# A change to a kernel

A Trainium2 kernel in raw Bass. Each change is traced through the code before it is run; then its result is given, and at the end why.

## The inputs

From the reference program:

~~~python
kernel_name = 'mk_flamingo_gated_d1_seqx_r8_a310d7'
~~~

The reference program's inputs, by name, type and shape:

~~~text
x: float32 [64, 64, 128]
ctx_1024: float32 [64, 64, 128]
g_xattn: float32 [1]
g_ffn: float32 [1]
L0_xattn_Wq: float32 [1024, 128]
L0_xattn_Wk: float32 [1024, 128]
L0_xattn_Wv: float32 [1024, 128]
L0_xattn_Wu: float32 [128, 1024]
L0_xattn_bu: float32 [128]
L0_xattn_qn_w: float32 [64]
L0_xattn_qn_b: float32 [64]
L0_xattn_kn_w: float32 [64]
L0_xattn_kn_b: float32 [64]
L0_ffn_Wg: float32 [128, 8]
L0_ffn_W1: float32 [8, 128, 512]
L0_ffn_b1: float32 [8, 512]
L0_ffn_W2: float32 [8, 512, 128]
L0_ffn_b2: float32 [8, 128]
L0_ffn_Ws1: float32 [128, 512]
L0_ffn_bs1: float32 [512]
L0_ffn_Ws2: float32 [512, 128]
L0_ffn_bs2: float32 [128]
~~~

## The kernel

This version passes the check below. Parts that the changes do not touch are left out, as marked.

~~~python
import concourse.bass as bass
from concourse import mybir
from contextlib import ExitStack
F32 = mybir.dt.float32
F32R = mybir.dt.float32r
BF16 = mybir.dt.bfloat16
I32 = mybir.dt.int32
U32 = mybir.dt.uint32
ALU = mybir.AluOpType
ACT = mybir.ActivationFunctionType
AX = mybir.AxisListType
P = 128
B, S, D = 64, 64, 128
HEADS, HD = 16, 64
INNER = HEADS * HD
TOKENS = B * S
TILES = TOKENS // P
PAIRS = HEADS // 2
E, FF = 8, 512
NX = E + 1
CH = FF // P
GT = 4
GROUPS = TILES // GT
GN = GT * P
ROW = D + 1
REGION = TOKENS + P
SPARE = 8
NT = 72
LN_EPS = 1e-5
TOPK_EPS = 1e-9
SHARED = 0.1
def flamingo_block(nc, x, ctx, g_xattn, g_ffn, wqT, wkT, wvT, wuT, bu, qn_w, qn_b, kn_w, kn_b,
# ... lines 33 to 36 left out
    with ExitStack() as stack:
        def sb(name, shape, dt=F32):
            return stack.enter_context(nc.sbuf_tensor(name, shape, dt))
        def bank(name):
            return stack.enter_context(nc.psum_tensor(name, [P, 512], F32))
        def sem(name):
            return stack.enter_context(nc.semaphore(name))
# ... lines 44 to 90 left out
        BC = E * (FF + D) // P
# ... lines 92 to 131 left out
        before = sb("before", [P, P], BF16)
# ... lines 133 to 174 left out
            sem(n) for n in ("f_rank", "f_slot", "f_sent", "h_done", "act_ready", "fy_done", "f_x2"))
        ffw_ready, bias_in, bias_prep, bias_ready, gp_const, pad_ready, run0 = (
            sem(n) for n in ("ffw_ready", "bias_in", "bias_prep", "bias_ready", "gp_const", "pad_ready", "run0"))
        sc_step, sched_ready, padded = sem("sc_step"), sem("sched_ready"), sem("padded")
        r_in = [sem(f"r_in{k}") for k in range(4)]
        r_t, r_hi, r_lo, r_ix, r_h, r_act, r_ta, r_aT, r_y, r_yb = (
            sem(n) for n in ("r_t", "r_hi", "r_lo", "r_ix", "r_h", "r_act", "r_ta", "r_aT", "r_y", "r_yb"))
        r_sent = [sem(f"r_sent{k}") for k in range(4)]
        o_in, o_a, o_b = [[sem("o_in0"), sem("o_in1")], sem("o_a"), sem("o_b")]
        o_stored = sem("o_stored")
        routed = nc.dram_tensor("routed", [E * REGION + SPARE * P, ROW], F32, kind="Internal").ap()
        bias1 = nc.dram_tensor("bias1", [3, E * FF], BF16, kind="Internal").ap()
        bias2 = nc.dram_tensor("bias2", [3, E * D], BF16, kind="Internal").ap()
        results = nc.dram_tensor("results", [2 * TOKENS + 2 * E * P, D], F32, kind="Internal").ap()
        block = stack.enter_context(nc.Block())
        STEADY = range(2, TILES - 2)
        def steps(eng, step):
            for s in range(-2, STEADY.start):
                step(s, s % 2, s)
            with eng.Fori(0, len(STEADY) // 2) as i:
                for half in range(2):
                    step(2 * i + (STEADY.start + half), half, STEADY.start)
            for s in range(STEADY.stop, TILES + 1):
                step(s, s % 2, s)
        def wait_apart(eng, semaphore, value, *more):
            waits = [(semaphore, value), *more]
            for _, count in waits:
                if not isinstance(count, int):
                    eng.compute_val(count)
            eng.wait_ge(ident_ready, 1)
            for which, count in waits:
                eng.wait_ge(which, count)
        def has(s):
            return 0 <= s < TILES
        def groups(eng, group):
            group(0, 0, False)
            with eng.Fori(0, GROUPS // 2 - 1) as i:
                for half in range(2):
                    group(2 * i + (1 + half), 1 - half, False)
            group(GROUPS - 1, (GROUPS - 1) % 2, True)
        ROUTED = range(4, NT - 4)
        def row_steps(eng, step):
            for n in range(-2, ROUTED.start):
                step(n, n % 4, n)
            with eng.Fori(0, len(ROUTED) // 4) as i:
                for u in range(4):
                    step(4 * i + (ROUTED.start + u), (ROUTED.start + u) % 4, ROUTED.start)
            for n in range(ROUTED.stop, NT + 1):
                step(n, n % 4, n)
        def tile_of_sched(what, n):
            return sched_i[0:1, what, n:n + 1] if isinstance(n, int) else sched_i[0:1, what, bass.ds(n, 1)]
        def is_row_tile(n):
            return 0 <= n < NT
        def tile_of(a, t):
            return a[:, t, :] if isinstance(t, int) else a[:, bass.ds(t, 1), :].rearrange("p a d -> p (a d)")
        @block.sync
        def _(sp):
            for c in range(4):
                n = TILES // 4
                sp.dma_start(x_res[:, c * n:(c + 1) * n, :], x_v[:, c * n:(c + 1) * n, :]).then_inc(x_in, 16)
                if c == 0:
                    for t in range(2):
                        sp.dma_start(c_in[:, t, :], ctx_v[:, t, :]).then_inc(c_loaded[t], 16)
                    for n_, w in enumerate((wqT, wkT, wvT)):
                        sp.dma_start(w_raw[:, n_, :], w).then_inc(wq_in, 16)
            sp.dma_start(wu_sb[:, :, :], wuT.rearrange("(c p) n -> p c n", p=P)).then_inc(wu_in, 16)
            sp.dma_start(wg_raw[:, :], wg).then_inc(ffw_in, 16)
            sp.dma_start(w1_raw[:, 0:E, :], w1.rearrange("e h f -> h e f")).then_inc(ffw_in, 16)
            sp.dma_start(w1_raw[:, E, :], ws1).then_inc(ffw_in, 16)
            sp.dma_start(w2_sb[:, 0:E, :, :].rearrange("p e c n -> p (e c) n"),
                         w2.rearrange("e f h -> (e f) h").rearrange("(k p) n -> p k n", p=P)).then_inc(ffw_in, 16)
            sp.dma_start(w2_sb[:, E, :, :], ws2.rearrange("(c p) n -> p c n", p=P)).then_inc(ffw_in, 16)
            sp.dma_start(bs1_sb[:, :], bs1).then_inc(ffw_in, 16)
            with sp.Fori(0, TILES // 2 - 1) as i:
                for half in range(2):
                    sp.compute_val(2 * i + (half + 2))
                    wait_apart(sp, xt_done, 2 * i + (half + 1))
                    sp.dma_start(c_in[:, half, :], ctx_v[:, bass.ds(2 * i + (half + 2), 1), :].rearrange("p a d -> p (a d)")
                                 ).then_inc(c_loaded[half], 16)
            sp.wait_ge(sched_ready, 1)
            sp.wait_ge(pad_ready, 2)
            for e in range(E):
                count = sp.value_load(cnt_i[0:1, e:e + 1], min_val=0, max_val=TOKENS)
                sp.dma_start(routed[bass.ds(count + e * REGION, P), :], pad[:, e, :]).then_inc(padded, 16)
            sp.dma_start(routed[E * REGION:E * REGION + SPARE * P, :].rearrange("(k p) n -> p k n", p=P), pad[:, E:2 * E, :]).then_inc(padded, 16)
            sp.wait_ge(padded, 16 * (E + 1))
            sp.wait_ge(f_sent, 16 * 2 * GT * GROUPS)
            def step(n, q, k):
                if is_row_tile(k + 2):
                    row = sp.value_load(tile_of_sched(1, n + 2), min_val=0, max_val=E * REGION + SPARE * P - P)
                    if k + 2 >= 4:
                        sp.wait_ge(r_t, n - 1)
                        sp.wait_ge(r_ix, n - 1)
                    b4 = (q + 2) % 4
                    sp.dma_start(xs_in[:, b4, :], routed[bass.ds(row, P), :]).then_inc(r_in[b4], 16)
            row_steps(sp, step)
            for k in range(4):
                sp.wait_ge(r_sent[k], 16 * (NT // 4))
            res_v = results[0:2 * TOKENS, :].rearrange("(c t p) d -> p c t d", c=2, p=P)
            for g in range(GROUPS):
                if g >= 2:
                    sp.wait_ge(o_b, GT * (g - 1))
                for c in range(2):
                    sp.dma_start(y_in[:, g % 2, c, :, :], res_v[:, c, GT * g:GT * g + GT, :]).then_inc(o_in[g % 2], 16)
            sp.wait_ge(o_stored, 16 * GROUPS)
        @block.scalar
        def _(sc):
            for n, src in enumerate((g_xattn, g_ffn)):
                sc.dma_start(gates[:, n:n + 1], src.rearrange("(a n) -> a n", a=1).partition_broadcast(P).rearrange("p a n -> p (a n)")).then_inc(const_in, 16)
            sc.dma_start(bu_b[:, :], bu.rearrange("(a n) -> a n", a=1).partition_broadcast(P).rearrange("p a n -> p (a n)")).then_inc(const_in, 16)
            for n, src in enumerate((qn_w, qn_b, kn_w, kn_b)):
                for h in range(2):
                    sc.dma_start(lnw[h * HD:(h + 1) * HD, n:n + 1], src.rearrange("(p a) -> p a", a=1)).then_inc(const_in, 16)
            sc.dma_start(tgbs2[:, :], bs2.rearrange("(a n) -> a n", a=1).partition_broadcast(P).rearrange("p a n -> p (a n)")).then_inc(const_in, 16)
            sc.wait_ge(const_in, 12 * 16)
            nc.scalar.activation(tg[:, :], gates[:, :], ACT.Tanh).then_inc(tanh_ready, 1)
            def step(s, par, k):
                if has(k):
                    for j in range(2):
                        sc.wait_ge(qt_done, 2 * s + (j + 1))
                        nc.scalar.activation(qk_T[:, 0, 4 * j:4 * j + 4, :].rearrange("p a n -> p (a n)"), ps[6 + j][:, :],
                                             ACT.Identity, bias=lnw[:, 1:2], scale=lnw[:, 0:1]).then_inc(qT_ready, 1)
                if has(k + 1):
                    if k + 1 >= 1:
                        sc.wait_ge(ss_ready, 2 * s + 2)
                    for j in range(4):
                        sc.wait_ge(proj_done, 4 * s + (5 + j))
                        nc.scalar.activation(sq[:, j // 2, (j % 2) * 512:(j % 2) * 512 + 512], ps[j][:, :],
                                             ACT.Square, scale=HD ** -0.5).then_inc(sq_ready, 1)
                if has(k):
                    if k >= 2:
                        sc.wait_ge(o_done, 2 * s - 2)
                    for j in range(2):
                        sc.wait_ge(v_done, 2 * s + (j + 1))
                        nc.scalar.activation(v_sb[:, par, j * 512:(j + 1) * 512], ps[4 + j][:, :], ACT.Copy).then_inc(v_ready, 1)
                if has(k - 1):
                    sc.wait_ge(pt_done, 2 * s - 1)
                    nc.scalar.activation(prob_T[:, 0:4, :].rearrange("p a n -> p (a n)"), ps[6][:, :], ACT.Copy).then_inc(pt0_ready, 1)
                if has(k):
                    sc.wait_ge(sub_ready, 2 * s + 2)
                    p_all = prob[:, :, :, :].rearrange("p a b n -> p (a b n)")
                    nc.scalar.activation(p_all, p_all, ACT.Exp, scale=HD ** -0.5).then_inc(exp_ready, 1)
                if has(k - 1):
                    if k >= 2:
                        sc.wait_ge(y_done, s - 1)
                    for j in range(2):
                        sc.wait_ge(o_done, 2 * s + (j - 1))
                        nc.scalar.activation(o_T[:, :, j, :], ps[6 + j][:, :].rearrange("p (a n) -> p a n", a=PAIRS),
                                             ACT.Copy).then_inc(o_ready, 1)
                if has(k + 2):
                    sc.wait_ge(xt_done, s + 3)
                    nc.scalar.activation(xc_hi[:, par, :, :].rearrange("p a n -> p (a n)"), ps[6][:, 0:256], ACT.Copy).then_inc(xhi_ready, 1)
            steps(sc, step)
            def group(g, par, last):
                sc.wait_ge(f_t, g + 1)
                nc.scalar.activation(gT_hi, ps[6][:, :], ACT.Copy).then_inc(f_hi, 1)
                sc.wait_ge(f_dve, 15 * g + 2)
                nc.scalar.activation(gp, gp, ACT.Exp).then_inc(f_exp, 1)
                for c in range(CH):
                    sc.wait_ge(h_done, CH * g + (c + 1))
                    nc.scalar.activation(act[:, c, :], ps[c][:, :], ACT.Silu, bias=bs1_sb[:, c:c + 1]).then_inc(act_ready, 1)
            groups(sc, group)
            def row_step(n, q, k):
                par = q % 2
                if is_row_tile(k + 2):
                    if k >= 0:
                        sc.wait_ge(r_h, n + 1)
                    sc.wait_ge(r_t, n + 3)
                    nc.scalar.activation(xs_hi[:, par, :], ps[6 + par][:, 0:P], ACT.Copy).then_inc(r_hi, 1)
                if is_row_tile(k + 1):
                    if k + 1 >= 2:
                        sc.wait_ge(r_ta, n)
                    sc.wait_ge(r_h, n + 2)
                    nc.scalar.activation(hid[:, 1 - par, :], ps[1 - par][:, :], ACT.Silu).then_inc(r_act, 1)
                if is_row_tile(k - 1):
                    b4 = (q - 1) % 4
                    sc.wait_ge(r_y, n)
                    if k - 1 >= 4:
                        sc.wait_ge(r_sent[b4], 4 * (n - 1 - b4) if isinstance(n, int) else 4 * (n - (1 + b4)))
                    nc.scalar.activation(yb[:, b4, :], ps[4 + (1 - par)][:, 0:D], ACT.Copy).then_inc(r_yb, 1)
            row_steps(sc, row_step)
            for g in range(GROUPS):
                sc.wait_ge(o_b, GT * (g + 1))
                sc.dma_start(out_v[:, GT * g:GT * (g + 1), :], x_res[:, GT * g:GT * (g + 1), :]).then_inc(o_stored, 16)
        @block.gpsimd
        def _(gp_):
            nc.gpsimd.memset(ident[:, :], 0.0).then_inc(ones_ready, 1)
            gp_.wait_ge(ones_ready, 1)
            nc.gpsimd.affine_select(out=ident[:, :], in_=ident[:, :], compare_op=ALU.not_equal, fill=1.0,
                                    base=0, pattern=[[-1, P]], channel_multiplier=1).then_inc(ident_ready, 1)
            nc.gpsimd.memset(expo[:, :, :], -0.5).then_inc(expo_ready, 1)
            nc.gpsimd.memset(eps[:, :, :], LN_EPS).then_inc(expo_ready, 1)
            nc.gpsimd.iota(iot_i[:, :], pattern=[[1, E]], base=0, channel_multiplier=0).then_inc(expo_ready, 1)
            nc.gpsimd.iota(ebase_i[:, :], pattern=[[REGION, E]], base=0, channel_multiplier=0).then_inc(expo_ready, 1)
            nc.gpsimd.iota(tok_i[:, :, :], pattern=[[TOKENS, 2], [P, TILES]], base=0, channel_multiplier=1).then_inc(expo_ready, 1)
            nc.gpsimd.iota(i32s[:, 0:NT], pattern=[[1, NT]], base=0, channel_multiplier=0).then_inc(expo_ready, 1)
            nc.gpsimd.iota(i32s[:, 128:160], pattern=[[P, 32]], base=0, channel_multiplier=0).then_inc(expo_ready, 1)
            nc.gpsimd.iota(i32s[:, 200:200 + 2 * E], pattern=[[P, 2 * E]], base=2 * TOKENS, channel_multiplier=1).then_inc(expo_ready, 1)
            nc.gpsimd.memset(ones_b[:, :], 1.0).then_inc(expo_ready, 1)
            nc.gpsimd.memset(before[:, :], 1.0).then_inc(expo_ready, 1)
            gp_.wait_ge(expo_ready, 10)
            nc.gpsimd.tensor_copy(iot[:, :], iot_i[:, :]).then_inc(gp_const, 1)
            nc.gpsimd.tensor_copy(ebase[:, :], ebase_i[:, :]).then_inc(gp_const, 1)
            nc.gpsimd.tensor_copy(tile_n[:, :], i32s[:, 0:NT]).then_inc(gp_const, 1)
# ... lines 379 to 400 left out
            for n in range(3):
                at = slice(32 * n, 32 * n + 1)
                gp_.dma_start(b1_parts[at, :, :].rearrange("p e n -> p (e n)"), bias1[n:n + 1, :]).then_inc(bias_ready, 16)
                gp_.dma_start(b2_parts[at, :, :].rearrange("p e n -> p (e n)"), bias2[n:n + 1, :]).then_inc(bias_ready, 16)
            def step(s, par, k):
                if has(k + 2):
                    gp_.wait_ge(mv_ready, s + 3)
                    nc.gpsimd.tensor_tensor(xv_eps[:, :], mv[:, 1:2], eps[:, 0, 0:1], ALU.add).then_inc(xve_ready, 1)
                    gp_.wait_ge(xve_ready, s + 3)
                    nc.gpsimd.tensor_tensor(x_rstd[:, :], xv_eps[:, :], expo[:, 0, 0:1], ALU.pow).then_inc(xrs_ready, 1)
                if has(k + 1):
                    for n in range(2):
                        gp_.wait_ge(ss_ready, 2 * s + (3 + n))
                        nc.gpsimd.tensor_tensor(var_eps[:, n, :], ss[:, n, :], eps[:, n, :], ALU.add).then_inc(ve_ready, 1)
                        gp_.wait_ge(ve_ready, 2 * s + (3 + n))
                        nc.gpsimd.tensor_tensor(rstd[:, n, :], var_eps[:, n, :], expo[:, n, :], ALU.pow).then_inc(rstd_ready, 1)
                if has(k):
                    gp_.wait_ge(rinv_ready, s + 1)
                    pv = prob[:, :, :, :].rearrange("p a b n -> p (a b) n")
                    nc.gpsimd.tensor_tensor(pv, pv, rinv[:, :].unsqueeze(2).to_broadcast([P, 2 * PAIRS, S]), ALU.mult).then_inc(p_ready, 1)
            steps(gp_, step)
            gp_.wait_ge(ffw_in, 6 * 16)
            nc.gpsimd.tensor_copy(w1_hi[:, :, :], w1_raw[:, :, :]).then_inc(ffw_ready, 1)
            nc.gpsimd.tensor_copy(wg_hi[:, :], wg_raw[:, :]).then_inc(ffw_ready, 1)
            gp_.wait_ge(ffw_ready, 2)
            nc.gpsimd.tensor_tensor(w1_lo[:, :, :], w1_raw[:, :, :], w1_hi[:, :, :].bitcast(F32), ALU.subtract).then_inc(ffw_ready, 1)
            nc.gpsimd.tensor_tensor(wg_lo[:, :], wg_raw[:, :], wg_hi[:, :].bitcast(F32), ALU.subtract).then_inc(ffw_ready, 1)
            def norm2(g):
                gp_.wait_ge(f_mv, GT * g + GT)
                nc.gpsimd.tensor_tensor(gve[:, :], gmv[:, :, 1], eps[:, 0, 0:GT], ALU.add).then_inc(f_ve, 1)
                gp_.wait_ge(f_ve, g + 1)
                nc.gpsimd.tensor_tensor(grs[:, :], gve[:, :], expo[:, 0, 0:GT], ALU.pow).then_inc(f_rs, 1)
            def group(g, par, last):
                if not last:
                    norm2(g + 1)
                wait_apart(gp_, f_slot, g + 1, (f_row, 2 * g + 2))
                for c in range(2):
                    for j in range(GT):
                        gp_.indirect_dma_start(out=routed[:, :], out_offset=bass.IndirectOffsetOnAxis(ap=slot[:, par, c, j:j + 1], axis=0),
                                               in_=rows[:, par, c, j, :], in_offset=None).then_inc(f_sent, 16)
            gp_.wait_ge(y_done, TILES)
            nc.gpsimd.memset(pad[:, :, :], 0.0).then_inc(pad_ready, 1)
            gp_.wait_ge(pad_ready, 1)
            nc.gpsimd.tensor_copy(pad[:, :, D].bitcast(I32), i32s[:, 200:200 + 2 * E]).then_inc(pad_ready, 1)
            norm2(0)
            groups(gp_, group)
            def row_step(n, q, k):
                if is_row_tile(k - 1):
                    b4 = (q - 1) % 4
                    wait_apart(gp_, r_yb, n)
                    gp_.indirect_dma_start(out=results[:, :], out_offset=bass.IndirectOffsetOnAxis(ap=xs_ix[:, b4:b4 + 1], axis=0),
                                           in_=yb[:, b4, :], in_offset=None).then_inc(r_sent[b4], 16)
            row_steps(gp_, row_step)
        @block.vector
        def _(ve):
            ve.wait_ge(wq_in, 48)
            for n in range(2):
                nc.vector.tensor_reduce(w_mean[:, n, :], w_raw[:, n, :].rearrange("p (h d) -> p h d", h=HEADS), AX.X, ALU.add).then_inc(wprep, 1)
            ve.wait_ge(wprep, 2)
            nc.vector.tensor_scalar(w_mean[:, :, :], w_mean[:, :, :], 1.0 / HD, None, ALU.mult).then_inc(wprep, 1)
            ve.wait_ge(wprep, 3)
            for n in range(2):
                wv_ = w_raw[:, n, :].rearrange("p (h d) -> p h d", h=HEADS)
                nc.vector.tensor_tensor(wv_, wv_, w_mean[:, n, :].unsqueeze(2).to_broadcast([P, HEADS, HD]), ALU.subtract).then_inc(wprep, 1)
            ve.wait_ge(wprep, 5)
            nc.vector.tensor_copy(w_hi[:, :, :], w_raw[:, :, :]).then_inc(wprep, 1)
            ve.wait_ge(wprep, 6)
            nc.vector.tensor_tensor(w_lo[:, :, :], w_raw[:, :, :], w_hi[:, :, :].bitcast(F32), ALU.subtract).then_inc(w_ready, 1)
            ve.wait_ge(tanh_ready, 1)
            nc.vector.tensor_scalar(tgbu[:, :], bu_b[:, :], tg[:, 0:1], None, ALU.mult).then_inc(tgbu_ready, 1)
            ve.wait_ge(x_in, 64)
            def step(s, par, k):
                if has(k + 2):
                    if k + 2 >= 1:
                        ve.wait_ge(xn_ready, s + 2)
                    xt = x_res[:, s + 2, :] if isinstance(s, int) else x_res[:, bass.ds(s + 2, 1), :].rearrange("p a d -> p (a d)")
                    nc.vector.bn_stats(bn6[:, :], xt).then_inc(bn_done, 1)
                    wait_apart(ve, bn_done, s + 3)
                    nc.vector.bn_aggr(mv[:, :], bn6[:, :]).then_inc(mv_ready, 1)
                if has(k):
                    for j in range(2):
                        ve.wait_ge(kt_done, 2 * s + (j + 1))
                        nc.vector.tensor_scalar(qk_T[:, 1, 4 * j:4 * j + 4, :].rearrange("p a n -> p (a n)"), ps[6 + j][:, :],
                                                lnw[:, 2:3], lnw[:, 3:4], ALU.mult, ALU.add).then_inc(kT_ready, 1)
                if has(k + 2):
                    ve.wait_ge(xrs_ready, s + 3)
                    if k + 2 >= 1:
                        ve.wait_ge(xt_done, s + 2)
# ... lines 489 to 529 left out
                if has(k - 1):
                    ve.wait_ge(y_done, s)
                    xs = x_res[:, s - 1, :] if isinstance(s, int) else x_res[:, bass.ds(s - 1, 1), :].rearrange("p a d -> p (a d)")
                    if k >= 2:
                        ve.wait_ge(x1_ready, s - 1)
# ... lines 535 to 537 left out
            ve.wait_ge(tgbu_ready, 1)
            steps(ve, step)
            ve.wait_ge(x1_ready, TILES)
            nc.vector.tensor_scalar(tg01[:, :], tg[:, 1:2], SHARED, None, ALU.mult).then_inc(run0, 1)
            nc.vector.memset(run[:, 0, :], 0.0).then_inc(run0, 1)
            nc.vector.memset(rows3[:, :], 0.0).then_inc(run0, 1)
            ve.wait_ge(run0, 3)
            for n in range(3):
                nc.vector.memset(rows3[32 * n:32 * n + 1, :], 1.0).then_inc(rows3_ready, 1)
            nc.vector.tensor_scalar(tgbs2[:, :], tgbs2[:, :], tg01[:, 0:1], None, ALU.mult).then_inc(run0, 1)
            ve.wait_ge(run0, 4)
            ve.wait_ge(gp_const, 5)
            def norm2(g, par, reused=False):
                for j in range(GT):
                    nc.vector.bn_stats(gb6[:, j, :], tile_of(x_res, GT * g + j)).then_inc(f_bn, 1)
                for j in range(GT):
                    wait_apart(ve, f_bn, GT * g + (j + 1))
                    nc.vector.bn_aggr(gmv[:, j, :], gb6[:, j, :]).then_inc(f_mv, 1)
                ve.wait_ge(f_rs, g + 1)
                if reused:
                    ve.wait_ge(f_sent, 2 * GT * 16 * (g - 1))
                for j in range(GT):
                    nc.vector.tensor_scalar(rows[:, par, 0, j, 0:D], tile_of(x_res, GT * g + j), gmv[:, j, 0:1], grs[:, j:j + 1],
                                            ALU.subtract, ALU.mult).then_inc(f_xn, 1)
            def group(g, par, last):
                ve.wait_ge(f_xn, GT * g + GT)
                nc.vector.tensor_copy(rows[:, par, 1, :, 0:D], rows[:, par, 0, :, 0:D]).then_inc(f_row, 1)
                dest = tok_i[:, :, GT * g:GT * g + GT] if isinstance(g, int) else tok_i[:, :, bass.ds(GT * g, GT)]
                nc.vector.tensor_copy(rows[:, par, :, :, D].bitcast(I32), dest).then_inc(f_row, 1)
                ve.wait_ge(f_hi, g + 1)
# ... lines 568 to 572 left out
                nc.vector.tensor_tensor(gp, lg, gm.unsqueeze(2).to_broadcast([P, GT, E]), ALU.subtract).then_inc(f_dve, 1)
                if not last:
                    norm2(g + 1, 1 - par, not (isinstance(g, int) and g == 0))
                ve.wait_ge(f_exp, g + 1)
                nc.vector.tensor_reduce(gs, gp, AX.X, ALU.add).then_inc(f_dve, 1)
# ... lines 578 to 588 left out
                ve.wait_ge(f_dve, 15 * g + 6)
                nc.vector.tensor_scalar(gs, gs, TOPK_EPS, None, ALU.add).then_inc(f_dve, 1)
                ve.wait_ge(f_dve, 15 * g + 7)
                nc.vector.reciprocal(gs, gs).then_inc(f_dve, 1)
# ... lines 593 to 596 left out
                ve.wait_ge(f_dve, 15 * g + 10)
                wt = wtok[:, GT * g:GT * g + GT, :] if isinstance(g, int) else wtok[:, bass.ds(GT * g, GT), :]
                nc.vector.tensor_scalar(wt, gw, tg[:, 1:2], None, ALU.mult).then_inc(f_ab2, 1)
                for c in range(2):
                    nc.vector.tensor_tensor(oh[:, c, :, :], iot[:, :].unsqueeze(1).to_broadcast([P, GT, E]),
# ... lines 602 to 606 left out
                for j in range(2, GT + 1):
                    ve.wait_ge(f_dve, 15 * g + (10 + j))
                    nc.vector.tensor_tensor(chosen[:, 1, j, :] if j < GT else total[:, :], chosen[:, 1, j - 1, :], chosen[:, 0, j - 1, :],
                                            ALU.add).then_inc(f_dve, 1)
                ve.wait_ge(f_rank, g + 1)
# ... lines 612 to 620 left out
                nc.vector.tensor_reduce(slotf, hit, AX.X, ALU.add).then_inc(f_c, 1)
                ve.wait_ge(f_c, 6 * g + 6)
                nc.vector.tensor_copy(slot[:, par, :, :], slotf).then_inc(f_slot, 1)
                ve.wait_ge(fy_done, g + 1)
                xg = x_res[:, GT * g:GT * g + GT, :] if isinstance(g, int) else x_res[:, bass.ds(GT * g, GT), :]
                xg = xg.rearrange("p j d -> p (j d)")
                nc.vector.scalar_tensor_tensor(y8, ps[4][:, :], tg01[:, 0:1], xg, ALU.mult, ALU.add).then_inc(f_x2, 1)
                ve.wait_ge(f_x2, 2 * g + 1)
                nc.vector.tensor_tensor(xg.rearrange("p (j d) -> p j d", j=GT), y8.rearrange("p (j d) -> p j d", j=GT),
                                        tgbs2[:, :].unsqueeze(1).to_broadcast([P, GT, D]), ALU.add).then_inc(f_x2, 1)
            norm2(0, 0)
            groups(ve, group)
            ve.wait_ge(f_c, 6 * GROUPS)
            chain = [0]
            def link(ins):
                chain[0] += 1
                ins.then_inc(sc_step, 1)
                ve.wait_ge(sc_step, chain[0])
            cnt = run[:, GROUPS % 2, :]
            link(nc.vector.tensor_copy(cnt_i[:, :], cnt))
            link(nc.vector.tensor_tensor(big[:, 1:E, :], big[:, 0, :].unsqueeze(1).to_broadcast([P, E - 1, 32]),
                                         cnt[:, 1:E].unsqueeze(2).to_broadcast([P, E - 1, 32]), ALU.is_lt))
            link(nc.vector.tensor_scalar(big[:, 0, :], big[:, 0, :], cnt[:, 0:1], None, ALU.is_lt))
            link(nc.vector.tensor_reduce(nt[:, :], big[:, :, :], AX.X, ALU.add))
            link(nc.vector.tensor_copy(cum[:, 0, :], nt[:, :]))
            src = 0
            for sh in (1, 2, 4):
                link(nc.vector.tensor_copy(cum[:, 1 - src, 0:sh], cum[:, src, 0:sh]))
                link(nc.vector.tensor_tensor(cum[:, 1 - src, sh:E], cum[:, src, sh:E], cum[:, src, 0:E - sh], ALU.add))
                src = 1 - src
            link(nc.vector.tensor_tensor(past[:, :, :], tile_n[:, :].unsqueeze(2).to_broadcast([P, NT, E]),
                                         cum[:, src, :].unsqueeze(1).to_broadcast([P, NT, E]), ALU.is_ge))
            link(nc.vector.tensor_reduce(sched[:, 0, :], past[:, :, :], AX.X, ALU.add))
            link(nc.vector.tensor_tensor(past[:, :, :], past[:, :, :], nt[:, :].unsqueeze(1).to_broadcast([P, NT, E]), ALU.mult))
            link(nc.vector.tensor_reduce(sched[:, 1, :], past[:, :, :], AX.X, ALU.add))
            link(nc.vector.tensor_tensor(sched[:, 1, :], tile_n[:, :], sched[:, 1, :], ALU.subtract))
            link(nc.vector.tensor_scalar(sched[:, 2, :], sched[:, 0, :], float(REGION), None, ALU.mult))
            link(nc.vector.tensor_scalar(sched[:, 1, :], sched[:, 1, :], float(P), None, ALU.mult))
            link(nc.vector.tensor_tensor(sched[:, 1, :], sched[:, 1, :], sched[:, 2, :], ALU.add))
            link(nc.vector.tensor_scalar(sched[:, 0, :], sched[:, 0, :], float(E - 1), None, ALU.min))
            nc.vector.tensor_copy(sched_i[:, :, :], sched[:, 0:2, :]).then_inc(sched_ready, 1)
            def row_step(n, q, k):
                par = q % 2
                if is_row_tile(k + 1):
                    b4 = (q + 1) % 4
                    ve.wait_ge(r_in[b4], 4 * (n + (1 - b4)) + 16)
                    if k + 1 >= 4:
                        ve.wait_ge(r_sent[b4], 4 * (n + (1 - b4)))
                    nc.vector.tensor_copy(xs_ix[:, b4:b4 + 1], xs_in[:, b4, D:ROW].bitcast(I32)).then_inc(r_ix, 1)
                if is_row_tile(k + 2):
                    ve.wait_ge(r_hi, n + 3)
                    nc.vector.tensor_tensor(xs_lo[:, par, :], ps[6 + par][:, 0:P], xs_hi[:, par, :].bitcast(F32), ALU.subtract).then_inc(r_lo, 1)
                if is_row_tile(k):
                    if k >= 2:
                        ve.wait_ge(r_y, n - 1)
                    ve.wait_ge(r_ta, n + 1)
                    nc.vector.tensor_copy(hid_T[:, par, :], ps[2 + par][:, :]).then_inc(r_aT, 1)
            row_steps(ve, row_step)
            for g in range(GROUPS):
                ve.wait_ge(o_in[g % 2], 32 * (g // 2 + 1))
                for j in range(GT):
                    t = GT * g + j
                    nc.vector.scalar_tensor_tensor(x_res[:, t, :], y_in[:, g % 2, 0, j, :], wtok[:, t, 0:1], x_res[:, t, :],
                                                   ALU.mult, ALU.add).then_inc(o_a, 1)
                for j in range(GT):
                    t = GT * g + j
                    ve.wait_ge(o_a, t + 1)
                    nc.vector.scalar_tensor_tensor(x_res[:, t, :], y_in[:, g % 2, 1, j, :], wtok[:, t, 1:2], x_res[:, t, :],
                                                   ALU.mult, ALU.add).then_inc(o_b, 1)
        @block.tensor
        def _(pe):
            pe.wait_ge(ident_ready, 1)
            pe.wait_ge(w_ready, 1)
            pe.wait_ge(wu_in, 16)
            def project(out_bank, par, src, w, cols):
                nc.tensor.matmul(out_bank, xc_hi[:, par, src, :], w_hi[:, w, cols], start=True, stop=False)
                nc.tensor.matmul(out_bank, xc_hi[:, par, src, :], w_lo[:, w, cols], start=False, stop=False)
                return nc.tensor.matmul(out_bank, xc_lo[:, par, src, :], w_hi[:, w, cols], start=False, stop=True)
            def step(s, par, k):
                cols = (slice(0, 512), slice(512, 1024))
                if has(k):
                    pe.wait_ge(qn_ready, 4 * s + 4)
                    if has(k + 1):
                        pe.wait_ge(xlo_ready, s + 2)
                    if k >= 2:
                        pe.wait_ge(o_ready, 2 * s - 2)
                        pe.wait_ge(y_read, s - 1)
                    for n, (done, free) in enumerate(((qt_done, None), (kt_done, qT_ready))):
                        for j in range(2):
                            if free is not None:
                                pe.wait_ge(free, 2 * s + (j + 1))
                            for a in range(4):
# ... lines 713 to 715 left out
                if has(k + 1):
                    if not has(k):
                        pe.wait_ge(xlo_ready, s + 2)
                    opar = 1 - par
# ... lines 720 to 772 left out
                if has(k - 1):
                    pe.wait_ge(o_ready, 2 * s)
                    for p in range(PAIRS):
                        last = nc.tensor.matmul(ps[7][:, 0:D], o_T[:, p, :, :].rearrange("p b n -> p (b n)"), wu_sb[:, p, :],
                                                start=(p == 0), stop=(p == PAIRS - 1))
                    last.then_inc(y_done, 1)
            steps(pe, step)
            pe.wait_ge(ffw_ready, 4)
            pe.wait_ge(y_read, TILES)
            def group(g, par, last):
                pe.wait_ge(f_xn, GT * g + GT)
                for j in range(GT):
                    last_ = nc.tensor.transpose(ps[6][:, j * P:(j + 1) * P], rows[:, par, 0, j, 0:D], ident[:, :])
                last_.then_inc(f_t, 1)
                pe.wait_ge(f_lo, g + 1)
                for j in range(GT):
                    for n, (a, w) in enumerate(((gT_lo, wg_lo), (gT_lo, wg_hi), (gT_hi, wg_lo), (gT_hi, wg_hi))):
                        last_ = nc.tensor.matmul(ps[7][:, j * E:(j + 1) * E], a[:, j * P:(j + 1) * P], w[:, :], start=(n == 0), stop=(n == 3))
                last_.then_inc(f_lg, 1)
                for c in range(CH):
                    fs = slice(c * P, (c + 1) * P)
                    nc.tensor.matmul(ps[c][:, :], w1_hi[:, E, fs], gT_hi, start=True, stop=False)
                    nc.tensor.matmul(ps[c][:, :], w1_hi[:, E, fs], gT_lo, start=False, stop=False)
                    nc.tensor.matmul(ps[c][:, :], w1_lo[:, E, fs], gT_hi, start=False, stop=True).then_inc(h_done, 1)
                for c in range(CH):
                    pe.wait_ge(act_ready, CH * g + (c + 1))
                for j in range(GT):
                    for c in range(CH):
                        last_ = nc.tensor.matmul(ps[4][:, j * D:(j + 1) * D], act[:, c, j * P:(j + 1) * P], w2_sb[:, E, c, :],
                                                 start=(c == 0), stop=(c == CH - 1))
                last_.then_inc(fy_done, 1)
                pe.wait_ge(f_dve, 15 * g + 15)
                for j in range(GT):
                    out_j = ps[7][:, 128 + j * E:128 + (j + 1) * E]
                    nc.tensor.matmul(out_j, before[:, :], chosen[:, 0, j, :], start=True, stop=(j == 0))
                    if j > 0:
                        nc.tensor.matmul(out_j, ones_b[:, :], chosen[:, 1, j, :], start=False, stop=True)
                nc.tensor.matmul(ps[7][:, 256:256 + E], ones_b[:, :], total[:, :], start=True, stop=True).then_inc(f_rank, 1)
            groups(pe, group)
            pe.wait_ge(sched_ready, 1)
            pe.wait_ge(bias_ready, 96)
            pe.wait_ge(rows3_ready, 3)
            def row_step(n, q, k):
                par = q % 2
                if is_row_tile(k + 1):
                    e_in = pe.value_load(tile_of_sched(0, n + 1), min_val=0, max_val=E - 1)
                if is_row_tile(k - 1):
                    e_out = pe.value_load(tile_of_sched(0, n - 1), min_val=0, max_val=E - 1)
                if is_row_tile(k + 1):
                    pe.wait_ge(r_lo, n + 2)
                    if k + 1 >= 2:
                        pe.wait_ge(r_act, n)
                    h = ps[1 - par][:, :]
                    def of(w):
                        return w[:, bass.ds(e_in, 1), :].rearrange("p a n -> p (a n)")
                    nc.tensor.matmul(h, rows3[:, :], of(b1_parts), start=True, stop=False)
                    nc.tensor.matmul(h, xs_hi[:, 1 - par, :], of(w1_hi), start=False, stop=False)
                    nc.tensor.matmul(h, xs_hi[:, 1 - par, :], of(w1_lo), start=False, stop=False)
                    nc.tensor.matmul(h, xs_lo[:, 1 - par, :], of(w1_hi), start=False, stop=True).then_inc(r_h, 1)
                if is_row_tile(k + 2):
                    b4 = (q + 2) % 4
                    pe.wait_ge(r_in[b4], 4 * (n + (2 - b4)) + 16)
                    if k + 2 >= 2:
                        pe.wait_ge(r_lo, n + 1)
                    nc.tensor.transpose(ps[6 + par][:, 0:P], xs_in[:, b4, 0:D], ident[:, :]).then_inc(r_t, 1)
                if is_row_tile(k - 1):
                    pe.wait_ge(r_aT, n)
                    if k - 1 >= 2:
                        pe.wait_ge(r_yb, n - 2)
                    y = ps[4 + (1 - par)][:, 0:D]
                    nc.tensor.matmul(y, rows3[:, :], b2_parts[:, bass.ds(e_out, 1), :].rearrange("p a n -> p (a n)"), start=True, stop=False)
                    w2e = w2_sb[:, bass.ds(e_out, 1), :, :].rearrange("p a c n -> p (a c) n")
                    for c in range(CH):
                        last_ = nc.tensor.matmul(y, hid_T[:, 1 - par, c * P:(c + 1) * P], w2e[:, c, :], start=False, stop=(c == CH - 1))
                    last_.then_inc(r_y, 1)
                if is_row_tile(k):
                    pe.wait_ge(r_act, n + 1)
                    if k >= 2:
                        pe.wait_ge(r_aT, n - 1)
                    for c in range(CH):
                        last_ = nc.tensor.transpose(ps[2 + par][:, c * P:(c + 1) * P], hid[:, par, c * P:(c + 1) * P], ident[:, :])
                    last_.then_inc(r_ta, 1)
            row_steps(pe, row_step)
_INS = ['x', 'ctx_1024', 'g_xattn', 'g_ffn', 'L0_xattn_Wq', 'L0_xattn_Wk', 'L0_xattn_Wv', 'L0_xattn_Wu', 'L0_xattn_bu',
        'L0_xattn_qn_w', 'L0_xattn_qn_b', 'L0_xattn_kn_w', 'L0_xattn_kn_b', 'L0_ffn_Wg', 'L0_ffn_W1', 'L0_ffn_b1',
        'L0_ffn_W2', 'L0_ffn_b2', 'L0_ffn_Ws1', 'L0_ffn_bs1', 'L0_ffn_Ws2', 'L0_ffn_bs2']
_TRANSPOSED = ('L0_xattn_Wq', 'L0_xattn_Wk', 'L0_xattn_Wv', 'L0_xattn_Wu')
_BY_HIDDEN_UNIT = ('L0_ffn_bs1',)
def kernel(**inputs):
    import numpy as np
    import concourse.bacc as bacc
    from concourse.bass_utils import run_bass_kernel_spmd
    nc = bacc.Bacc("TRN2", target_bir_lowering=False, num_devices=1)
    arrays, args = {}, []
    for name in _INS:
        a = np.asarray(inputs[name])
        if name in _TRANSPOSED:
            a = a.T
        if name in _BY_HIDDEN_UNIT:
            a = a.reshape(-1, P).T
        a = np.ascontiguousarray(a)
        arrays[f"in_{name}"] = a
        args.append(nc.dram_tensor(f"in_{name}", a.shape, mybir.dt.from_np(a.dtype), kind="ExternalInput").ap())
    args.append(nc.dram_tensor("out_x", [B, S, D], F32, kind="ExternalOutput").ap())
    flamingo_block(nc, *args)
    r = run_bass_kernel_spmd(nc, [arrays], core_ids=[0])
    return r.results[0]["out_x"]
~~~

## The check

Each version is built for the chip and then run in the instruction-level simulator with its race detector on. The run must end, and the outputs must be finite and agree with the reference within bounds. A version can fail by a data race, a semaphore race, a deadlock, NaN or inf, wrong values, a read of memory that it has not written, or a refusal by the build. The simulator fills memory that was never written with NaN and refuses most reads of bytes that still belong to an earlier tile.

## Change 1, to the kernel above

~~~diff
--- before.py
+++ after.py
@@ -213,14 +213,15 @@
                     group(2 * i + (1 + half), 1 - half, False)
             group(GROUPS - 1, (GROUPS - 1) % 2, True)
         ROUTED = range(4, NT - 4)
+        RU = 8
         def row_steps(eng, step):
             for n in range(-2, ROUTED.start):
-                step(n, n % 4, n)
-            with eng.Fori(0, len(ROUTED) // 4) as i:
-                for u in range(4):
-                    step(4 * i + (ROUTED.start + u), (ROUTED.start + u) % 4, ROUTED.start)
+                step(n, n % 4, n, n + 2)
+            with eng.Fori(0, len(ROUTED) // RU) as i:
+                for u in range(RU):
+                    step(RU * i + (ROUTED.start + u), (ROUTED.start + u) % 4, ROUTED.start, u)
             for n in range(ROUTED.stop, NT + 1):
-                step(n, n % 4, n)
+                step(n, n % 4, n, n - ROUTED.stop)
         def tile_of_sched(what, n):
             return sched_i[0:1, what, n:n + 1] if isinstance(n, int) else sched_i[0:1, what, bass.ds(n, 1)]
         def is_row_tile(n):
@@ -259,7 +260,7 @@
             sp.dma_start(routed[E * REGION:E * REGION + SPARE * P, :].rearrange("(k p) n -> p k n", p=P), pad[:, E:2 * E, :]).then_inc(padded, 16)
             sp.wait_ge(padded, 16 * (E + 1))
             sp.wait_ge(f_sent, 16 * 2 * GT * GROUPS)
-            def step(n, q, k):
+            def step(n, q, k, u):
                 if is_row_tile(k + 2):
                     row = sp.value_load(tile_of_sched(1, n + 2), min_val=0, max_val=E * REGION + SPARE * P - P)
                     if k + 2 >= 4:
@@ -334,7 +335,7 @@
                     sc.wait_ge(h_done, CH * g + (c + 1))
                     nc.scalar.activation(act[:, c, :], ps[c][:, :], ACT.Silu, bias=bs1_sb[:, c:c + 1]).then_inc(act_ready, 1)
             groups(sc, group)
-            def row_step(n, q, k):
+            def row_step(n, q, k, u):
                 par = q % 2
                 if is_row_tile(k + 2):
                     if k >= 0:
@@ -444,7 +445,7 @@
             nc.gpsimd.tensor_copy(pad[:, :, D].bitcast(I32), i32s[:, 200:200 + 2 * E]).then_inc(pad_ready, 1)
             norm2(0)
             groups(gp_, group)
-            def row_step(n, q, k):
+            def row_step(n, q, k, u):
                 if is_row_tile(k - 1):
                     b4 = (q - 1) % 4
                     wait_apart(gp_, r_yb, n)
@@ -659,7 +660,7 @@
             link(nc.vector.tensor_tensor(sched[:, 1, :], sched[:, 1, :], sched[:, 2, :], ALU.add))
             link(nc.vector.tensor_scalar(sched[:, 0, :], sched[:, 0, :], float(E - 1), None, ALU.min))
             nc.vector.tensor_copy(sched_i[:, :, :], sched[:, 0:2, :]).then_inc(sched_ready, 1)
-            def row_step(n, q, k):
+            def row_step(n, q, k, u):
                 par = q % 2
                 if is_row_tile(k + 1):
                     b4 = (q + 1) % 4
@@ -812,16 +813,20 @@
             pe.wait_ge(sched_ready, 1)
             pe.wait_ge(bias_ready, 96)
             pe.wait_ge(rows3_ready, 3)
-            def row_step(n, q, k):
+            expert = {}
+            def row_step(n, q, k, u):
                 par = q % 2
                 if is_row_tile(k + 1):
                     e_in = pe.value_load(tile_of_sched(0, n + 1), min_val=0, max_val=E - 1)
+                    expert[u + 1] = e_in
                 if is_row_tile(k - 1):
-                    e_out = pe.value_load(tile_of_sched(0, n - 1), min_val=0, max_val=E - 1)
+                    e_out = expert[u - 1] if u >= 2 else None
+                    if e_out is None:
+                        e_out = pe.value_load(tile_of_sched(0, n - 1), min_val=0, max_val=E - 1)
+                if is_row_tile(k):
+                    pe.wait_ge(r_act, n + 1)
                 if is_row_tile(k + 1):
                     pe.wait_ge(r_lo, n + 2)
-                    if k + 1 >= 2:
-                        pe.wait_ge(r_act, n)
                     h = ps[1 - par][:, :]
                     def of(w):
                         return w[:, bass.ds(e_in, 1), :].rearrange("p a n -> p (a n)")
@@ -832,13 +837,9 @@
                 if is_row_tile(k + 2):
                     b4 = (q + 2) % 4
                     pe.wait_ge(r_in[b4], 4 * (n + (2 - b4)) + 16)
-                    if k + 2 >= 2:
-                        pe.wait_ge(r_lo, n + 1)
                     nc.tensor.transpose(ps[6 + par][:, 0:P], xs_in[:, b4, 0:D], ident[:, :]).then_inc(r_t, 1)
                 if is_row_tile(k - 1):
                     pe.wait_ge(r_aT, n)
-                    if k - 1 >= 2:
-                        pe.wait_ge(r_yb, n - 2)
                     y = ps[4 + (1 - par)][:, 0:D]
                     nc.tensor.matmul(y, rows3[:, :], b2_parts[:, bass.ds(e_out, 1), :].rearrange("p a n -> p (a n)"), start=True, stop=False)
                     w2e = w2_sb[:, bass.ds(e_out, 1), :, :].rearrange("p a c n -> p (a c) n")
@@ -846,9 +847,6 @@
                         last_ = nc.tensor.matmul(y, hid_T[:, 1 - par, c * P:(c + 1) * P], w2e[:, c, :], start=False, stop=(c == CH - 1))
                     last_.then_inc(r_y, 1)
                 if is_row_tile(k):
-                    pe.wait_ge(r_act, n + 1)
-                    if k >= 2:
-                        pe.wait_ge(r_aT, n - 1)
                     for c in range(CH):
                         last_ = nc.tensor.transpose(ps[2 + par][:, c * P:(c + 1) * P], hid[:, par, c * P:(c + 1) * P], ident[:, :])
                     last_.then_inc(r_ta, 1)
~~~

### Trace

1. Hunks in order.
- `RU = 8`; `row_steps` unrolls eight tiles per trip and passes a fourth argument `u`.
- The SP, ACT, GpSimd and DVE step functions take `u`; their bodies are unchanged.
- PE: an `expert` dict of loaded register values replaces most second `value_load` calls for `e_out`.
- PE: `pe.wait_ge(r_act, n + 1)` moves to the head of the step under `is_row_tile(k)`; `pe.wait_ge(r_act, n)` before h (ps[0], ps[1]) goes.
- PE: `pe.wait_ge(r_lo, n + 1)` before the transpose into ps[6]/ps[7] goes.
- PE: `pe.wait_ge(r_yb, n - 2)` before y (ps[4]/ps[5]) goes.
- PE: `pe.wait_ge(r_aT, n - 1)` before the transposes into ps[2]/ps[3] goes.

2. Loop coverage. `ROUTED = range(4, 68)` holds 64 tiles, so 64 // 8 = 8 trips. Trip 0 covers n = 4..11 and trip 7 covers 60..67. The slot is `(4 + u) % 4` and n = 8i + 4 + u, so n % 4 is the same slot. The prologue is -2..3 and the epilogue 68..72. Counts such as `4 * (n + (1 - b4)) + 16` depend only on n and b4. No tile is skipped or repeated.

3. Does `expert[u - 1]` name the right tile? It was stored at u - 2 as tile (n - 2) + 1 = n - 1.
- Prologue: n = 1 has u = 3 and takes expert[2], stored at n = -1 (u = 1) for tile 0. n = 3 has u = 5 and takes expert[4], tile 2.
- Loop: u = 0 and 1 load afresh. u = 2 takes expert[1], stored at u = 0 of the same trip; u = 7 takes expert[6], stored at u = 5.
- Epilogue: n = 70 (u = 2) takes expert[1] from n = 68, tile 69. n = 72 (u = 4) takes expert[3] from n = 70, tile 71.

No value from outside the body or from a previous trip is used. `sched_i` is final after `pe.wait_ge(sched_ready, 1)`.

4. Can the hoisted `r_act` wait close a cycle? At PE step n it needs Silu(n), which ACT issues in its step n - 1. That needs `r_h` n + 1 (PE step n - 1) and `r_ta` n (the end of PE step n - 1). Ahead of it ACT runs xs_hi(n + 1), needing `r_t` n + 2, also from PE step n - 1. Still earlier is yb(n - 3), needing `r_y` n - 2 from PE step n - 2 and an old send. All of these precede the wait in PE order. `r_lo` n + 2 comes from DVE step n - 1, whose predecessors need PE steps no later than n - 1. No cycle forms.

5. h banks. h(n + 1) overwrites the bank of tile n - 1, read by Silu(n - 1). For n >= 0 the step has waited for `r_act` n + 1, above the old n. At n = -1 the bank has no earlier row tile, and for n = 71 and 72 there is no h. Closed.

6. Transpose into ps[6 + par] for tile n + 2. Readers of tile n are xs_hi(n) and xs_lo(n). With n from 0 to 69, `is_row_tile(k + 1)` is also true, so `pe.wait_ge(r_lo, n + 2)` has just passed. xs_lo(n) follows xs_hi(n) through `r_hi`. The stronger count covers the removed one.

7. Transposes into ps[2 + par] for tile n. The reader of tile n - 2 is the hid_T copy, needing `r_aT` n - 1. For n = 2..71, `is_row_tile(k - 1)` holds and `pe.wait_ge(r_aT, n)` stands just above. At n = 72 there is no transpose. Closed by that line.

8. y bank: y(n - 1) goes to `ps[4 + (1 - par)]`, last read for tile n - 3 by the ACT copy to `yb`. Is that read ordered without `r_yb`? In ACT's `row_step` the order is xs_hi(n + 2), Silu(n + 1), yb(n - 1). So yb(n - 3) is issued in ACT step n - 2 and Silu(n) in ACT step n - 1. The Trainium skill's PSUM page states that the ScalarE queue is strict FIFO, so `r_act` reaching n + 1 stands behind yb(n - 3).
- First case, n = 3: `r_act` >= 4 means Silu(3) from ACT step 2; yb(0) is in ACT step 1. Ordered.
- Middle, n = 36: Silu(36) in ACT step 35, yb(33) in ACT step 34. Ordered.
- n = 71: `r_act` >= 72, Silu(71) in ACT step 70; yb(68) in ACT step 69. Ordered.

9. Last trip, n = 72, u = 4, k = 72. `is_row_tile(72)` is false, so the hoisted `r_act` wait is not emitted. `is_row_tile(71)` is true: PE waits `r_aT` >= 72 and writes y(71) to ps[4 + 1] = ps[5]. The earlier occupant is tile 69, also in ps[5]; the old code waited `r_yb` >= 70, exactly for its read.

What PE knows by then: its last ACT wait is `r_act` >= 72 at step 71. Silu(71) is issued in ACT step 70 before yb(69), which is the last part of that same step. So `r_act` = 72 does not cover yb(69).

10. Does `r_aT` >= 72 bring the order indirectly? The DVE copy of hid_T(71) waits `r_y` >= 70 and `r_ta` >= 72. Both are PE increments; `r_y` = 70 says y(69) was written, not read. Earlier DVE waits: step 70 has `r_sent[3]` >= 4 * (70 + 1 - 3) = 272, that is 17 sends, through tile 67, implying yb(67) only. The last `r_hi` wait is 72 at DVE step 69, for xs_hi(71), issued in ACT step 69, before even yb(68). No route carries yb(69) to PE.

Other direction: ACT's yb(69) waits `r_y` >= 70 and `r_sent[1]` >= 4 * 68 = 272. A late send of tile 65 may hold it while PE goes through steps 71 and 72: y(70) needs `r_aT` 71, the transposes of 71 need Silu(71), already done, and the DVE copy needs only those. The y(71) bias matmul with `start=True` may then write ps[5] while or before ACT reads y(69).

11. Same bank, same partitions, TensorE write against ScalarE read with nothing between them. The Trainium skill's PSUM page says such a pair must be guarded by bank and quadrant. In the usual timing yb(69) would be finished long before, so the numbers could well be right; the missing order remains on every schedule.

12. Other buffers: xs_hi and xs_lo reuse still rests on ACT's `r_h` n + 1, hid on `r_ta`, hid_T on DVE's `r_y`, and xs_in on SP's `r_t` and `r_ix`. None of these waits was altered. No new tensor or operand form appears; `bass.ds(e_out, 1)` has its former bounds.

13. Weighing: three removals are covered by surviving waits. The fourth is covered up to n = 71 and exposed in the final step. The forecast is a data race on ps[5] between the tile-69 yb copy and the tile-71 y matmul; the remaining doubt is whether the detector judges by order or by observed time.

Verdict before the run: it fails with a data race (chance of passing: 10 in 100).

### Result

The version failed with a data race.

~~~text
PsumBankConflict: PSUM bank conflict (core 0): PE WRITE(ps5) and the earlier Activation READ(ps5) both use PSUM bank 5, partitions 0-31, and nothing orders them: the earlier instruction is Activation instruction #691 and engine PE is only synchronized with Activation instructions through #690.
Prior Instruction I-1065 : ACT Activation wait:S[r_sent1]>=272 out=[dt.float32@spo_set+1152:[[2064, 128], [1, 128]]] in=[dt.float32@ps5_set:[[512, 128], [1, 128]], 0, 1, 0] func=ActivationFunctionType.Copy  update:S[r_yb]++1
Current Instruction I-5153 :  PE Matmult out=[dt.float32@ps5_set:[[512, 128], [1, 128]]] in=[dt.bfloat16@b2_parts_set:R[PE_tmp_5151][[1024, 128], [1, 128]], dt.bfloat16@rows3_set:[[128, 128], [1, 128]]] start_tensor_calc=True stop_tensor_calc=False tile_size=(128, 128) tile_position=(0, 0) 
~~~

## Trying a fix

Steps 9 to 11 found this: Activation instruction #691 is the yb(69) copy (`r_sent1` >= 272), PE is synchronized only through #690, and the write to ps5 is the y(71) bias matmul. Only n = 72 lacks the hoisted `r_act` wait, so only that step needs `r_yb` back.

~~~diff
--- before.py
+++ after.py
@@ -841,4 +841,6 @@
                 if is_row_tile(k - 1):
                     pe.wait_ge(r_aT, n)
+                    if not is_row_tile(k):
+                        pe.wait_ge(r_yb, n - 2)
                     y = ps[4 + (1 - par)][:, 0:D]
                     nc.tensor.matmul(y, rows3[:, :], b2_parts[:, bass.ds(e_out, 1), :].rearrange("p a n -> p (a n)"), start=True, stop=False)
~~~

At n = 72 PE now waits `r_yb` >= 70, which counts yb(69), before it writes ps[5]. That copy needs only `r_y` >= 70 and the send of tile 65, both independent of step 72, so no cycle forms. A later `r_yb` increment follows the counted ones in ACT order. Steps up to 71 keep the cover of `r_act`. A small doubt remains over a second conflict that the first report hid. Chance of passing: 93 in 100.

The patched version passed the check.

The pass confirms that one `r_yb` wait at n = 72 is enough for the check; the patched version was not run on a chip. It cures the fault and gives up the removal of that wait in one step. "Only n = 72 lacks the hoisted `r_act` wait" is too wide: n = -2 and -1 lack it too, but they write no y. The other removed waits were not tested singly.

## Why change 1 failed

The skill's PSUM page gives the rule: two engines' accesses to one bank and quadrant need an order between them. The original wait, `r_yb` >= n - 2, was 70 at n = 72 and so counted yb(69).

A chip has no order there either: if ACT's copy runs late, PE can overwrite ps5 first, or the two can collide (error 1004, wrong data). Not run.

The trace in hindsight. The forecast was right, and for the real cause. Step 9 and the first paragraph of step 10 decided it.

Step 4 is false in "`r_ta` n (the end of PE step n - 1)". ACT step n - 1 waits `sc.wait_ge(r_ta, n)` with its own n, so the count is n - 1, met at the end of PE step n - 2. No cycle forms either way.

Step 10 is false in saying that a late send of tile 65 may hold yb(69) while PE goes through steps 71 and 72. DVE step 68 itself waits `r_sent[1]` >= 4 * (68 + 1 - 1) = 272 before it copies the index of tile 69, and the hid_T copies of tiles 70 and 71, which PE needs for `r_aT` 71 and 72, come later in DVE order. That send is therefore done before PE reaches y(70) or y(71). It still does not order yb(69) before y(71), so the verdict stands.

The result settles step 13's doubt: the detector reports "nothing orders them", judging by order. The patched version's pass agrees with steps 5 to 8, which found the other removed waits covered. No step rested on left-out lines.

To carry over. When a semaphore wait is dropped because another wait in the same unrolled step implies it, check the first and last steps, where the guard of the covering wait (`is_row_tile(k)`) can be false while the guarded write (`is_row_tile(k - 1)`) still happens.
